# A change to a kernel

A Trainium2 kernel in raw Bass. Each change is traced through the code before it is run; then its result is given, and at the end why.

## The inputs

From the reference program:

~~~python
kernel_name = 'mk_adj_ffn_d4_adj_r2_48a1cf'
~~~

The reference program's inputs, by name, type and shape:

~~~text
x: float32 [64, 128, 128]
adj: int32 [64, 128, 128]
L0_gnn_W: float32 [128, 128]
L0_gnn_a: float32 [256, 1]
L0_ffn_gamma: float32 [128]
L0_ffn_beta: float32 [128]
L0_ffn_Wr: float32 [128, 8]
L0_ffn_br: float32 [8]
L0_ffn_W1: float32 [8, 128, 256]
L0_ffn_b1: float32 [8, 256]
L0_ffn_W2: float32 [8, 256, 128]
L0_ffn_b2: float32 [8, 128]
L1_gnn_W_q: float32 [128, 128]
L1_gnn_b_q: float32 [128]
L1_gnn_W_k: float32 [128, 128]
L1_gnn_b_k: float32 [128]
L1_gnn_W_v: float32 [128, 128]
L1_gnn_b_v: float32 [128]
L1_gnn_W_o: float32 [128, 128]
L1_gnn_b_o: float32 [128]
L1_gnn_dist_scale: float32 []
L1_ffn_Wr: float32 [128, 8]
L1_ffn_br: float32 [8]
L1_ffn_ln_g: float32 [8, 128]
L1_ffn_ln_b: float32 [8, 128]
L1_ffn_W1: float32 [8, 128, 512]
L1_ffn_b1: float32 [8, 512]
L1_ffn_W2: float32 [8, 512, 128]
L1_ffn_b2: float32 [8, 128]
L2_gnn_W_msg: float32 [128, 128]
L2_gnn_W_upd: float32 [128, 128]
L2_gnn_bias: float32 [128]
L2_ffn_W_fx: float32 [512, 128]
L2_ffn_b_fx: float32 [512]
L2_ffn_W_x: float32 [512, 128]
L2_ffn_b_x: float32 [512]
L2_ffn_W_slice: float32 [64, 64]
L2_ffn_b_slice: float32 [64]
L2_ffn_temperature: float32 [1, 8, 1, 1]
L2_ffn_hy_in_w: float32 [1168, 512]
L2_ffn_hy_conv_w: float32 [640, 3]
L2_ffn_hy_conv_b: float32 [640]
L2_ffn_hy_dt_bias: float32 [8]
L2_ffn_hy_A_log: float32 [8]
L2_ffn_hy_D: float32 [8]
L2_ffn_hy_fcD_w: float32 [8, 512]
L2_ffn_hy_norm_w: float32 [512]
L2_ffn_hy_out_w: float32 [512, 512]
L2_ffn_out_w: float32 [128, 512]
L2_ffn_out_b: float32 [128]
L3_gnn_a0: float32 [128, 1]
L3_gnn_a1: float32 [128, 1]
L3_gnn_a2: float32 [128, 1]
L3_gnn_a3: float32 [128, 1]
L3_gnn_bias: float32 [128]
L3_ffn_Wr: float32 [128, 8]
L3_ffn_W1s: float32 [128, 512]
L3_ffn_b1s: float32 [512]
L3_ffn_W2s: float32 [512, 128]
L3_ffn_b2s: float32 [128]
L3_ffn_W1p: float32 [8, 128, 512]
L3_ffn_b1p: float32 [8, 512]
L3_ffn_W2p: float32 [8, 512, 128]
L3_ffn_b2p: float32 [8, 128]
~~~

## The kernel

This version passes the check below. Parts that the changes do not touch are left out, as marked.

~~~python
from contextlib import ExitStack
import concourse.bass as bass
from concourse import mybir
ALU = mybir.AluOpType
ACT = mybir.ActivationFunctionType
F32 = mybir.dt.float32
F32R = mybir.dt.float32r
I32 = mybir.dt.int32
U32 = mybir.dt.uint32
AX_X = mybir.AxisListType.X
P = 128
GB = 4
# ... lines 13 to 242 left out
                adjacency(1, 1, 0)
                normalise(1)
                with dve.Fori(0, c.turns) as i:
                    for u in range(2):
                        g = i * 2 + u
                        penalty(g + 1)
                        adjacency(g + 2, u, i + 1)
                        normalise(g + 2, g + 1)
                        dve.wait_ge(exp_done.sem, exp_done.done(g))
                        dve.reciprocal(rden[:], den[u][:]).then_inc(inv_done.sem, 1)
                        dve.wait_ge(inv_done.sem, inv_done.done(g))
                        for b in range(GB):
                            last = dve.tensor_scalar(hs[u][:, b, :], h_bank[u][:, b * P:(b + 1) * P], rden[:, b:b + 1], None,
                                                     ALU.mult)
                        last.then_inc(hs_done.sem, 1)
                        scores(g + 1, 1 - u)
                        dve.wait_ge(gelu_done.sem, gelu_done.done(g))
                        dve.tensor_tensor(xg[:, g, :, :], xg[:, g, :, :], hp[:].rearrange("p (b f) -> p b f", b=GB), ALU.add)\
                            .then_inc(x_added.sem, 1)
                        dve.wait_ge(x_added.sem, x_added.done(g))
                        for b in range(GB):
                            dve.bn_stats(sg[:, g, b, :], xg[:, g, b, :])
            @block.tensor
            def _(pe):
                def turn(g, before=None):
                    pe.wait_ge(xn_ready.sem, xn_ready.done(g))
                    if before is not None:
                        pe.wait_ge(xT_copied.sem, xT_copied.done(before))
                        pe.wait_ge(pen_done.sem, pen_done.done(before))
                    for b in range(GB):
                        last = pe.transpose(turned[:, b * P:(b + 1) * P], xn[:, b, :], c.ident[:])
                    last.then_inc(xT_ready.sem, 1)
                    pe.wait_ge(adj_ready.sem, adj_ready.done(g))
                    for b in range(GB):
                        last = pe.transpose(turned_adj[:, b * P:(b + 1) * P], adj_f[:, b, :], c.ident[:])
                    last.then_inc(adjT_ready.sem, 1)
                def products(g, u, before=None):
                    pe.wait_ge(xT_copied.sem, xT_copied.done(g))
                    if before is not None:
                        pe.wait_ge(max_done.sem, max_done.done(before))
                    pe.matmul(s1_bank[:], wa1b[:], xT[:], start=True, stop=True)
                    for b in range(GB):
                        pe.matmul(s2_bank[:, b:b + 1], xT[:, b * P:(b + 1) * P], wa[:, 1:2], start=True, stop=True)
                    for b in range(GB):
                        last = pe.matmul(h_bank[u][:, b * P:(b + 1) * P], xT[:, b * P:(b + 1) * P], w[:], start=True, stop=True)
                    last.then_inc(products_ready.sem, 1)
                pe.wait_ge(loaded, 32)
                pe.transpose(turned[:, 0:P], w[:], c.ident[:]).then_inc(prepared, 1)
                pe.wait_ge(prepared, 2)
                pe.matmul(turned[:, 0:2], wT[:], a12[:], start=True, stop=True).then_inc(prepared, 1)
                pe.wait_ge(prepared, 5)
                turn(0)
                products(0, 0)
                turn(1, 0)
                with pe.Fori(0, c.turns) as i:
                    for u in range(2):
                        g = i * 2 + u
                        products(g + 1, 1 - u, g)
                        turn(g + 2, g + 1)
                        pe.wait_ge(hs_done.sem, hs_done.done(g))
                        for b in range(GB):
                            last = pe.matmul(out[:, b * P:(b + 1) * P], score[u][:, b, :], hs[u][:, b, :], start=True, stop=True)
                        last.then_inc(out_ready.sem, 1)
def experts(c, tag, hidden, w1, b1, w2, b2, wr, br=None, gain=None, shift=None, routed_gain=False, double=False,
            shared=None, out=None):
    nc = c.nc
    ch = hidden // P
    first = 1 if shared else 0
    ne = E + first
    nk = ne * ch
    xg, sg = c.grouped(c.x), c.grouped(c.stats)
    meang, rstdg, ratiog = c.grouped(c.mean), c.grouped(c.rstd), c.grouped(c.ratio)
    SLOTS = 4
    PROD1, GELU, SPLIT, PROD2, YCOPY = 5, 4, 4, 2, 1
    NORM, TURN, COPY, CUT, ROUTE, TOP, TANH, PROBS = 0, 2, 3, 5, 5, 7, 9, 10
    HI_BY_ACT = (1, 2, 3) if ch == 2 else (1, 3)
    LO_BY_POOL = (3,)
    assert nk % SLOTS == 0 and ch > YCOPY and PROBS < nk - PROD1
    with ExitStack() as ctx:
        sb = lambda name, shape, dt=F32: c.sb(f"{tag}_{name}", shape, dt, ctx)
# ... lines 323 to 329 stand in the diff
        wr_sb, br_row, br_all = sb("wr", [P, E]), sb("br_row", [1, E]), sb("br_all", [P, E])
        iota, iota_i = sb("iota", [P, GB, E]), sb("iota_i", [P, GB, E], I32)
        shift_wide = sb("shift_wide", [P, P])
        xn, xf = sb("xn", [P, GB, P]), sb("xf", [P, T])
        x_hi = [sb(f"x_hi{u}", [P, T], F32R) for u in range(2)]
        x_lo = [sb(f"x_lo{u}", [P, T], F32R) for u in range(2)]
        g_full = [sb(f"g_full{k}", [P, T]) for k in range(SLOTS)]
        g_hi = [sb(f"g_hi{k}", [P, T], F32R) for k in range(SLOTS)]
        g_lo = [sb(f"g_lo{k}", [P, T], F32R) for k in range(SLOTS)]
        yT = [sb(f"yT{k}", [P, T]) for k in range(2)]
        probs = [sb(f"probs{u}", [P, GB, E]) for u in range(2)]
        logit, top = sb("logit", [P, GB, E]), sb("top", [P, GB, E])
        where, wheref = sb("where", [P, GB, E], U32), sb("wheref", [P, GB, E])
        gap, half, pa, pb = sb("gap", [P, GB]), sb("half", [P, GB]), sb("pa", [P, GB]), sb("pb", [P, GB])
        is_a, is_b = sb("is_a", [P, GB, E]), sb("is_b", [P, GB, E])
        hid = [c.ps(f"{tag}_hid{k}", ctx) for k in range(SLOTS)]
        ysum = [c.ps(f"{tag}_ysum{k}", ctx) for k in range(2)]
        yback, misc = c.ps(f"{tag}_yback", ctx), c.ps(f"{tag}_misc", ctx)
        small_in, chain, powed, prep, made = sem("small_in"), sem("chain"), sem("powed"), sem("prep"), sem("made")
        raw_in = [sem(f"raw_in{k}") for k in range(RAW)]
        raw_hi, raw_lo, b1_sum = sem("raw_hi"), sem("raw_lo"), sem("b1_sum")
        stored = sem("stored")
        hid_ready = Count(sem("hid_ready"), nk)
        gelu_done = Count(sem("gelu_done"), nk, SLOTS)
        second = Count(sem("second"), nk, SLOTS)
        hi_done = [Count(sem(f"hi_done{k}"), nk // SLOTS) for k in range(SLOTS)]
        lo_done = [Count(sem(f"lo_done{k}"), nk // SLOTS, 1) for k in range(SLOTS)]
        y_copied, turned_back, added = Count(sem("y_copied"), ne, 2), Count(sem("turned_back"), ne, 2), Count(sem("added"), ne, 1)
        xn_ready, xf_ready, gap_ready, tanh_ready = (
            Count(sem(n), 1) for n in ("xn_ready", "xf_ready", "gap_ready", "tanh_ready"))
        xT_ready, logit_ready, x_split, top_ready = (
            Count(sem(n), k, 1) for n, k in (("xT_ready", 1), ("logit_ready", 1), ("x_split", 2), ("top_ready", 5)))
        route = Count(sem("route"), 8)
        small = [(b1_rows[first * ch:nk, :], b1.rearrange("e (c h) -> (e c) h", h=P)), (b2_rows[first:ne, :], b2), (wr_sb[:], wr)]
        if shared:
            small += [(b1_rows[0:ch, :], shared[1].rearrange("(c h) -> c h", h=P)),
                      (b2_rows[0:1, :], shared[3].rearrange("(o d) -> o d", o=1))]
        if br is not None:
            small += [(br_row[:], br.rearrange("(o e) -> o e", o=1))]
        if gain is not None:
            small += [(gain_rows[:], gain), (shift_rows[:], shift)]
        def source(k):
            e = k % ne
            if k < ne:
                w = shared[0] if e < first else w1[e - first]
                return w.rearrange("d (c h) -> d c h", h=P)
            w = shared[2] if e < first else w2[e - first]
            return w.rearrange("(c h) d -> h c d", h=P)
        with nc.Block() as block:
            @block.sync
            def _(sp):
                for dst, src in small:
                    sp.dma_start(dst, src).then_inc(small_in, 16)
                for k in range(2 * ne):
                    if k >= RAW:
                        sp.wait_ge(raw_lo, k - RAW + 1)
                        if gain is not None and k - RAW < ne:
                            sp.wait_ge(b1_sum, k - RAW + 1)
                    sp.dma_start(raw[k % RAW][:], source(k)).then_inc(raw_in[k % RAW], 16)
                if out is not None:
                    og = out.rearrange("(g b) n d -> g n b d", b=GB)
                    with sp.Fori(0, c.turns) as i:
                        for u in range(2):
                            g = i * 2 + u
                            sp.wait_ge(added.sem, added.done(g, ne - 1))
                            sp.dma_start(og[g], xg[:, g, :, :]).then_inc(stored, 16)
                    sp.wait_ge(stored, 16 * c.groups)
            @block.gpsimd
            def _(pool):
                pool.iota(iota_i[:], pattern=[[0, GB], [1, E]], base=0, channel_multiplier=0).then_inc(made, 1)
                ln_pool(c, pool, powed, double)
                def split(g, n):
                    k = n % SLOTS
                    if k in LO_BY_POOL:
                        pool.wait_ge(hi_done[k].sem, hi_done[k].done(g, n // SLOTS))
                        pool.tensor_tensor(g_lo[k][:], g_full[k][:], g_hi[k][:].bitcast(F32), ALU.subtract)\
                            .then_inc(lo_done[k].sem, 1)
                for n in range(SPLIT):
                    split(0, n)
                with pool.Fori(0, c.turns) as i:
                    for u in range(2):
                        for m in range(nk):
                            split(i * 2 + u, m + SPLIT)
            @block.scalar
            def _(act):
                act.sem_inc(gelu_done.sem, gelu_done.credit)
                act.sem_inc(y_copied.sem, y_copied.credit)
                def copy_xT(g):
                    act.wait_ge(xT_ready.sem, xT_ready.done(g))
                    act.wait_ge(x_split.sem, x_split.done(g, -1))
                    act.wait_ge(logit_ready.sem, logit_ready.done(g, -1))
                    act.activation(xf[:], misc[:], ACT.Copy).then_inc(xf_ready.sem, 1)
                def tanh(g):
                    act.wait_ge(gap_ready.sem, gap_ready.done(g))
                    act.activation(half[:], gap[:], ACT.Tanh, scale=0.5).then_inc(tanh_ready.sem, 1)
                def gelu(g, u, n):
                    act.wait_ge(hid_ready.sem, hid_ready.done(g, n))
                    k = n % SLOTS
                    act.wait_ge(lo_done[k].sem, lo_done[k].done(g, n // SLOTS - 1))
                    act.activation(g_full[k][:], hid[k][:], ACT.Gelu, bias=b1T[:, n % nk:n % nk + 1])\
                        .then_inc(gelu_done.sem, 1)
                    if k in HI_BY_ACT:
                        act.wait_ge(gelu_done.sem, gelu_done.done(g, n))
                        act.wait_ge(second.sem, second.done(g, n - SLOTS))
                        act.activation(g_hi[k][:], g_full[k][:], ACT.Copy).then_inc(hi_done[k].sem, 1)
                def copy_y(g, u, e):
                    k = (u * ne + e) % 2
                    act.wait_ge(second.sem, second.done(g, e * ch + ch - 1))
                    act.wait_ge(turned_back.sem, turned_back.done(g, e - 2))
                    act.activation(yT[k][:], ysum[k][:], ACT.Identity, bias=b2T[:, e:e + 1]).then_inc(y_copied.sem, 1)
                for k in range(2 * ne):
                    if k == RAW:
                        copy_xT(0)
                        tanh(0)
                    act.wait_ge(raw_in[k % RAW], 16 * (k // RAW + 1))
                    if k == 0:
                        act.wait_ge(prep, 2)
                    e = k % ne
                    dst = (w1h if k < ne else w2h)[:, e * ch:(e + 1) * ch, :]
                    scale = gainT[:, e - first:e - first + 1] if gain is not None and k < ne and e >= first else 1.0
                    act.activation(dst, raw[k % RAW][:], ACT.Copy, scale=scale).then_inc(raw_hi, 1)
                act.wait_ge(prep, 5)
                for n in range(GELU):
                    gelu(0, 0, n)
                with act.Fori(0, c.turns) as i:
                    for u in range(2):
                        g = i * 2 + u
                        for m in range(nk):
                            gelu(g, u, m + GELU)
                            if (m + YCOPY) % ch == ch - 1 and m + YCOPY < nk:
                                copy_y(g, u, (m + YCOPY) // ch)
                            if m == COPY:
                                copy_xT(g + 1)
                            if m == TANH:
                                tanh(g + 1)
            @block.vector
            def _(dve):
                ln = Chain(dve, chain)
                link = ln.link
                for k in range(SLOTS):
                    dve.sem_inc(lo_done[k].sem, lo_done[k].credit)
                dve.sem_inc(added.sem, added.credit)
                dve.sem_inc(x_split.sem, x_split.credit)
                dve.sem_inc(top_ready.sem, top_ready.credit)
                ln_dve(c, dve, ln, powed, double)
                def normalise(g):
                    dve.wait_ge(xT_ready.sem, xT_ready.done(g, -1))
                    for b in range(GB):
                        last = dve.tensor_scalar(xn[:, b, :], xg[:, g, b, :], meang[:, g, b:b + 1], rstdg[:, g, b:b + 1],
                                                 ALU.subtract, ALU.mult)
                    last.then_inc(xn_ready.sem, 1)
                def cut(g, u):
                    dve.wait_ge(xf_ready.sem, xf_ready.done(g))
                    dve.tensor_copy(x_hi[u][:], xf[:]).then_inc(x_split.sem, 1)
                    dve.wait_ge(x_split.sem, x_split.done(g, 0))
                    dve.tensor_tensor(x_lo[u][:], xf[:], x_hi[u][:].bitcast(F32), ALU.subtract).then_inc(x_split.sem, 1)
                def top_two(g):
                    dve.wait_ge(logit_ready.sem, logit_ready.done(g))
                    for b in range(GB):
                        scale = ratiog[:, g, b:b + 1] if double and not routed_gain else 1.0
                        last = dve.scalar_tensor_tensor(logit[:, b, :], misc[:, b * E:(b + 1) * E], scale, br_all[:],
                                                        ALU.mult, ALU.add)
                    last.then_inc(top_ready.sem, 1)
                    dve.wait_ge(top_ready.sem, top_ready.done(g, 0))
                    dve.memset(c.pace[:], 0.0)
                    for b in range(GB):
                        last = dve.max(top[:, b, :], logit[:, b, :])
                    last.then_inc(top_ready.sem, 1)
                    dve.wait_ge(top_ready.sem, top_ready.done(g, 1))
                    dve.tensor_tensor(gap[:], top[:, :, 0], top[:, :, 1], ALU.subtract).then_inc(gap_ready.sem, 1)
                    for b in range(GB):
                        last = dve.max_index(where[:, b, :], top[:, b, :], logit[:, b, :])
                    last.then_inc(top_ready.sem, 1)
                    dve.wait_ge(top_ready.sem, top_ready.done(g, 2))
                    dve.tensor_copy(wheref[:], where[:]).then_inc(top_ready.sem, 1)
                    dve.wait_ge(top_ready.sem, top_ready.done(g, 3))
                    wide = [P, GB, E]
                    dve.tensor_tensor(is_a[:], iota[:], wheref[:, :, 0:1].to_broadcast(wide), ALU.is_equal)
                    dve.tensor_tensor(is_b[:], iota[:], wheref[:, :, 1:2].to_broadcast(wide), ALU.is_equal)\
                        .then_inc(top_ready.sem, 1)
                def two_probs(g, u):
                    dve.wait_ge(tanh_ready.sem, tanh_ready.done(g))
                    wide = [P, GB, E]
                    dve.tensor_scalar(pa[:], half[:], 0.5, 0.5, ALU.mult, ALU.add)
                    dve.tensor_scalar(pb[:], half[:], -0.5, 0.5, ALU.mult, ALU.add).then_inc(route.sem, 1)
                    dve.wait_ge(route.sem, route.done(g, 0))
                    dve.tensor_tensor(is_a[:], is_a[:], pa[:].unsqueeze(2).to_broadcast(wide), ALU.mult)
                    dve.tensor_tensor(is_b[:], is_b[:], pb[:].unsqueeze(2).to_broadcast(wide), ALU.mult)\
                        .then_inc(route.sem, 1)
                    dve.wait_ge(route.sem, route.done(g, 1))
                    dve.tensor_tensor(probs[u][:], is_a[:], is_b[:], ALU.add).then_inc(route.sem, 6)
                def split(g, u, n):
                    k = n % SLOTS
                    if k not in HI_BY_ACT:
                        dve.wait_ge(gelu_done.sem, gelu_done.done(g, n))
                        dve.wait_ge(second.sem, second.done(g, n - SLOTS))
                        dve.tensor_copy(g_hi[k][:], g_full[k][:]).then_inc(hi_done[k].sem, 1)
                    if k not in LO_BY_POOL:
                        dve.wait_ge(hi_done[k].sem, hi_done[k].done(g, n // SLOTS))
                        dve.tensor_tensor(g_lo[k][:], g_full[k][:], g_hi[k][:].bitcast(F32), ALU.subtract)\
                            .then_inc(lo_done[k].sem, 1)
                def add(g, u, e):
                    dve.wait_ge(turned_back.sem, turned_back.done(g, e))
                    dve.wait_ge(added.sem, added.done(g, e - 1))
                    if e == first:
                        dve.wait_ge(route.sem, route.done(g, 7))
                    for b in range(GB):
                        p = 1.0 if e < first else probs[u][:, b, e - first:e - first + 1]
                        last = dve.scalar_tensor_tensor(xg[:, g, b, :], yback[:, b * P:(b + 1) * P], p, xg[:, g, b, :],
                                                        ALU.mult, ALU.add)
                    last.then_inc(added.sem, 1)
                dve.wait_ge(prep, 1)
                dve.wait_ge(made, 1)
                dve.tensor_copy(iota[:], iota_i[:])
                dve.tensor_copy(b2T[:], yback[:, 0:ne])
                if gain is not None:
                    dve.tensor_copy(gainT[:], hid[0][:, 0:E])
                    link(dve.tensor_copy(shiftT[:], hid[1][:, 0:E]))
                if routed_gain:
                    dve.tensor_scalar(shift_wide[:], c.ones[:], shiftT[:, 0:1], None, ALU.mult)
                if br is None:
                    dve.memset(br_all[:], 0.0)
                dve.drain().then_inc(prep, 1)
                dve.wait_ge(prep, 3)
                if br is not None:
                    dve.tensor_copy(br_all[:], hid[2][:, 0:E])
                if routed_gain:
                    dve.tensor_scalar(wr_sb[:], wr_sb[:], gainT[:, 0:1], None, ALU.mult)
                dve.drain().then_inc(prep, 1)
                for k in range(2 * ne):
                    if k == RAW:
                        normalise(0)
                        cut(0, 0)
                        top_two(0)
                        two_probs(0, 0)
                    e = k % ne
                    dst, hi = ((w[:, e * ch:(e + 1) * ch, :]) for w in ((w1l, w1h) if k < ne else (w2l, w2h)))
                    dve.wait_ge(raw_hi, k + 1)
                    if gain is not None and k < ne and e >= first:
                        ins = dve.scalar_tensor_tensor(dst, raw[k % RAW][:], gainT[:, e - first:e - first + 1],
                                                       hi.bitcast(F32), ALU.mult, ALU.subtract)
                    else:
                        ins = dve.tensor_tensor(dst, raw[k % RAW][:], hi.bitcast(F32), ALU.subtract)
                    ins.then_inc(raw_lo, 1)
                if gain is not None:
                    dve.wait_ge(b1_sum, ne)
                    link(dve.tensor_copy(b1T[:], ysum[1][:, 0:nk]))
                    dve.tensor_tensor(b1T[:], b1T[:], ysum[0][:, 0:nk], ALU.add).then_inc(prep, 1)
                else:
                    dve.tensor_copy(b1T[:], ysum[1][:, 0:nk]).then_inc(prep, 1)
                for n in range(SPLIT):
                    split(0, 0, n)
                with dve.Fori(0, c.turns) as i:
                    for u in range(2):
                        g = i * 2 + u
                        for m in range(nk):
                            split(g, u, m + SPLIT)
                            if m == NORM:
                                normalise(g + 1)
                            if m == CUT:
                                cut(g + 1, 1 - u)
                            if m == TOP:
                                top_two(g + 1)
                            if m == PROBS:
                                two_probs(g + 1, 1 - u)
                            if m % ch == ch - 1:
                                add(g, u, m // ch)
                        if out is None:
                            dve.wait_ge(added.sem, added.done(g, ne - 1))
                            for b in range(GB):
                                dve.bn_stats(sg[:, g, b, :], xg[:, g, b, :])
            @block.tensor
            def _(pe):
                pe.sem_inc(second.sem, second.credit)
                pe.sem_inc(turned_back.sem, turned_back.credit)
                pe.sem_inc(xT_ready.sem, xT_ready.credit)
                pe.sem_inc(logit_ready.sem, logit_ready.credit)
                def turn(g):
                    pe.wait_ge(xn_ready.sem, xn_ready.done(g))
                    pe.wait_ge(top_ready.sem, top_ready.done(g, -1))
                    for b in range(GB):
                        last = pe.transpose(misc[:, b * P:(b + 1) * P], xn[:, b, :], c.ident[:])
                    last.then_inc(xT_ready.sem, 1)
                def router(g):
                    pe.wait_ge(xf_ready.sem, xf_ready.done(g))
                    for b in range(GB):
                        last = pe.matmul(misc[:, b * E:(b + 1) * E], xf[:, b * P:(b + 1) * P], wr_sb[:], start=True, stop=True)
                    last.then_inc(logit_ready.sem, 1)
                def product(out, hi, lo, x, y, start, stop):
                    pe.matmul(out, hi, x, start=start, stop=False)
                    pe.matmul(out, hi, y, start=False, stop=False)
                    return pe.matmul(out, lo, x, start=False, stop=stop)
                def first_product(g, u, n):
                    k = n % SLOTS
                    if n % nk == 0:
                        pe.wait_ge(x_split.sem, x_split.done(g, 2 * (n // nk) + 1))
                    pe.wait_ge(gelu_done.sem, gelu_done.done(g, n - SLOTS))
                    v = (u + n // nk) % 2
                    product(hid[k][:], w1h[:, n % nk, :], w1l[:, n % nk, :], x_hi[v][:], x_lo[v][:], True, True)\
                        .then_inc(hid_ready.sem, 1)
                def second_product(g, u, n):
                    k = n % SLOTS
                    pe.wait_ge(lo_done[k].sem, lo_done[k].done(g, n // SLOTS))
                    e = n // ch
                    if n % ch == 0:
                        pe.wait_ge(y_copied.sem, y_copied.done(g, e - 2))
                    product(ysum[(u * ne + e) % 2][:], w2h[:, n % nk, :], w2l[:, n % nk, :], g_hi[k][:], g_lo[k][:],
                            n % ch == 0, n % ch == ch - 1).then_inc(second.sem, 1)
                def turn_back(g, u, e):
                    k = (u * ne + e) % 2
                    pe.wait_ge(y_copied.sem, y_copied.done(g, e))
                    pe.wait_ge(added.sem, added.done(g, e - 1))
                    for b in range(GB):
                        last = pe.transpose(yback[:, b * P:(b + 1) * P], yT[k][:, b * P:(b + 1) * P], c.ident[:])
                    last.then_inc(turned_back.sem, 1)
                pe.wait_ge(small_in, 16 * len(small))
                pe.transpose(ysum[1][:, 0:nk], b1_rows[:], c.ident[0:nk, 0:nk])
                last = pe.transpose(yback[:, 0:ne], b2_rows[:], c.ident[0:ne, 0:ne])
                if gain is not None:
                    pe.transpose(hid[0][:, 0:E], gain_rows[:], c.ident[0:E, 0:E])
                    last = pe.transpose(hid[1][:, 0:E], shift_rows[:], c.ident[0:E, 0:E])
                last.then_inc(prep, 1)
                pe.wait_ge(prep, 2)
                if br is not None:
                    last = pe.matmul(hid[2][:, 0:E], c.ones[0:1, :], br_row[:], start=True, stop=not routed_gain)
                    if routed_gain:
                        last = pe.matmul(hid[2][:, 0:E], shift_wide[:], wr_sb[:], start=False, stop=True)
                    last.then_inc(prep, 1)
                else:
                    pe.sem_inc(prep, 1)
                pe.wait_ge(prep, 4)
                if gain is not None:
                    for k in range(ne):
                        if k == RAW:
                            turn(0)
                            router(0)
                        pe.wait_ge(raw_in[k % RAW], 16 * (k // RAW + 1))
                        for j in range(ch):
                            last = pe.matmul(ysum[0][:, k * ch + j:k * ch + j + 1], raw[k % RAW][:, j, :], shiftT[:, k:k + 1],
                                             start=True, stop=True)
                        last.then_inc(b1_sum, 1)
                else:
                    turn(0)
                    router(0)
                pe.wait_ge(prep, 5)
                pe.wait_ge(raw_lo, 2 * ne)
                for n in range(PROD1):
                    first_product(0, 0, n)
                for n in range(PROD2):
                    second_product(0, 0, n)
                with pe.Fori(0, c.turns) as i:
                    for u in range(2):
                        g = i * 2 + u
                        for m in range(nk):
                            first_product(g, u, m + PROD1)
                            second_product(g, u, m + PROD2)
                            if m == TURN:
                                turn(g + 1)
                            if m == ROUTE:
                                router(g + 1)
                            if m % ch == ch - 1:
                                turn_back(g, u, m // ch)
                if PROD2 % ch:
                    pe.matmul(ysum[0][:], w2h[:, 0, :], g_hi[0][:], start=False, stop=True)
def l0_experts(c):
    io = c.io
    row = lambda v: v.rearrange("(o d) -> o d", o=1).to_broadcast([E, P])
    experts(c, "e0", 256, io["L0_ffn_W1"], io["L0_ffn_b1"], io["L0_ffn_W2"], io["L0_ffn_b2"], io["L0_ffn_Wr"],
            br=io["L0_ffn_br"], gain=row(io["L0_ffn_gamma"]), shift=row(io["L0_ffn_beta"]), routed_gain=True, double=True)
def l1_experts(c):
    io = c.io
    experts(c, "e1", 512, io["L1_ffn_W1"], io["L1_ffn_b1"], io["L1_ffn_W2"], io["L1_ffn_b2"], io["L1_ffn_Wr"],
            br=io["L1_ffn_br"], gain=io["L1_ffn_ln_g"], shift=io["L1_ffn_ln_b"], double=True)
def l3_experts(c):
    io = c.io
    experts(c, "e3", 512, io["L3_ffn_W1p"], io["L3_ffn_b1p"], io["L3_ffn_W2p"], io["L3_ffn_b2p"], io["L3_ffn_Wr"],
            shared=(io["L3_ffn_W1s"], io["L3_ffn_b1s"], io["L3_ffn_W2s"], io["L3_ffn_b2s"]), out=io["out"])
HEADS = 8
DK = P // HEADS
def head_attention(c):
    nc, io = c.nc, c.io
    xg, sg = c.grouped(c.x), c.grouped(c.stats)
    meang, rstdg = c.grouped(c.mean), c.grouped(c.rstd)
    adjg = io["adj"].rearrange("(g b) i j -> g i b j", b=GB)
    row = lambda v: v.rearrange("(o d) -> o d", o=1)
    with ExitStack() as ctx:
        sb = lambda name, shape, dt=F32: c.sb("ha_" + name, shape, dt, ctx)
        sem = lambda name: c.sem("ha_" + name)
        w = {k: sb("w" + k, [P, P]) for k in "qkvo"}
        bias_rows, biasT, biasq4 = sb("bias_rows", [4, P]), sb("biasT", [P, 4]), sb("biasq4", [P, 1])
        bo_row, bv_col, ds, nds = sb("bo_row", [1, P]), sb("bv_col", [P, 1]), sb("ds", [1, 1]), sb("nds", [P, 1])
        head = sb("head", [P, HEADS])
        adj_i = [sb(f"adj_i{u}", [P, GB, P], I32) for u in range(2)]
        pen = [sb(f"pen{u}", [P, GB, P]) for u in range(2)]
        qT = [sb(f"qT{u}", [P, T]) for u in range(2)]
        km = [sb(f"km{u}", [P, HEADS, T]) for u in range(2)]
        va = [sb(f"va{u}", [P, GB, HEADS, DK + 1]) for u in range(2)]
        xn, xT, kT, oT = sb("xn", [P, GB, P]), sb("xT", [P, T]), sb("kT", [P, T]), sb("oT", [P, T])
        sc = [sb(f"sc{k}", [P, HEADS, P]) for k in range(2)]
        mx = [sb(f"mx{k}", [P, HEADS]) for k in range(2)]
        pT = [sb(f"pT{k}", [P, HEADS, P]) for k in range(2)]
        rd, on = sb("rd", [P, HEADS, 1]), sb("on", [P, HEADS, DK])
        scores = [c.ps(f"ha_scores{k}", ctx, (P, HEADS, P)) for k in range(2)]
        turned_w = c.ps("ha_turned_w", ctx, (P, HEADS, P))
        out, misc = c.ps("ha_out", ctx), c.ps("ha_misc", ctx)
        heads_o = out[:, 0:HEADS * (DK + 1)].rearrange("p (h d) -> p h d", h=HEADS)
        turned_o = out[:, 2 * P:3 * P]
        loaded, chain, powed, prep, head_made = (sem(n) for n in ("loaded", "chain", "powed", "prep", "head_made"))
        adj_in = [sem(f"adj_in{u}") for u in range(2)]
        score_ready, masked, max_done, sub_done, exp_done, wT_ready, wT_copied, o_ready, inv_done, on_done, oT_ready = (
            Count(sem(n), GB) for n in ("score_ready", "masked", "max_done", "sub_done", "exp_done", "wT_ready",
                                        "wT_copied", "o_ready", "inv_done", "on_done", "oT_ready"))
        oT_copied = Count(sem("oT_copied"), GB, 1)
        xn_ready, xT_ready, xT_copied, k_ready, k_copied, q_ready, q_copied, v_ready, v_copied, y_ready = (
            Count(sem(n), 1) for n in ("xn_ready", "xT_ready", "xT_copied", "k_ready", "k_copied", "q_ready", "q_copied",
                                       "v_ready", "v_copied", "y_ready"))
        far, pen_done, km_low, km_high = (Count(sem(n), 1) for n in ("far", "pen_done", "km_low", "km_high"))
# ... lines 747 to 1288 left out
def slices(c):
# ... lines 1290 to 1295 left out
    with ExitStack() as ctx:
# ... lines 1297 to 1335 left out
        with ExitStack() as ctx2:
            sb2 = lambda name, shape, dt=F32: c.sb("sw_" + name, shape, dt, ctx2)
            RAW = 4
            rows = [sb2(f"rows{k}", [P, CK * P]) for k in range(RAW)]
            rows_in = [sem(f"rows_in{k}") for k in range(RAW)]
# ... lines 1341 to 1366 left out
            with nc.Block() as block:
                @block.sync
                def _(sp):
                    for k, (src, n, _) in enumerate(cols):
                        if k == RAW:
                            for small_dst, small_src in smalls:
                                sp.dma_start(small_dst, small_src, allow_slow_non_contiguous=True).then_inc(small_in, 16)
                        if k >= RAW:
                            sp.wait_ge(rows_up, k - RAW + 1)
                        dst = rows[k % RAW][0:n, :]
                        if len(src.shape) == 3:
                            dst = dst.rearrange("p (j d) -> p j d", d=P)
                        sp.dma_start(dst, src).then_inc(rows_in[k % RAW], 16)
# ... lines 1380 to 1443 left out
                def _(pe):
                    for k, (_, n, _) in enumerate(cols):
                        pe.wait_ge(rows_in[k % RAW], 16 * (k // RAW + 1))
                        if k >= 2:
                            pe.wait_ge(rows_read, k - 1)
                        for j in range(CK):
                            last = pe.transpose(bank[k % 2][:, j * P:j * P + n], rows[k % RAW][0:n, j * P:(j + 1) * P], c.ident[0:n, 0:n])
# ... lines 1451 to 1996 left out
~~~

## The check

Each version is built for the chip and then run in the instruction-level simulator with its race detector on. The run must end, and the outputs must be finite and agree with the reference within bounds. A version can fail by a data race, a semaphore race, a deadlock, NaN or inf, wrong values, a read of memory that it has not written, or a refusal by the build. The simulator fills memory that was never written with NaN and refuses most reads of bytes that still belong to an earlier tile.

## Change 1, to the kernel above

~~~diff
--- before.py
+++ after.py
@@ -323,7 +323,7 @@
         sem = lambda name: c.sem(f"{tag}_{name}")
         w1h, w1l = sb("w1_hi", [P, nk, P], F32R), sb("w1_lo", [P, nk, P], F32R)
         w2h, w2l = sb("w2_hi", [P, nk, P], F32R), sb("w2_lo", [P, nk, P], F32R)
-        RAW = 4
+        RAW = 8
         raw = [sb(f"raw{k}", [P, ch, P]) for k in range(RAW)]
         b1_rows, b2_rows, gain_rows, shift_rows = sb("b1_rows", [nk, P]), sb("b2_rows", [ne, P]), sb("gain_rows", [E, P]), sb("shift_rows", [E, P])
         b1T, b2T, gainT, shiftT = sb("b1T", [P, nk]), sb("b2T", [P, ne]), sb("gainT", [P, E]), sb("shiftT", [P, E])
~~~

### Trace

1. The diff has one hunk, inside `experts`: `RAW = 4` becomes `RAW = 8`. It touches the list `raw` (tiles `[P, ch, P]`), the semaphores `raw_in[k]`, the slot index `k % RAW`, the count `16 * (k // RAW + 1)`, the reuse guard `k >= RAW`, and every `if k == RAW:` in the scalar, vector and tensor blocks. The other `RAW = 4` in `slices` is a separate local name and is unchanged.

2. Numbers first. `dve.max(top[:, b, :], logit[:, b, :])` fills a row of `E` columns, and `max_index` fills another. The Trainium skill describes Max8 as eight comparators, so a row of eight fits `E` = 8. The assertion `PROBS < nk - PROD1` with `ch` = 2 needs `nk` > 15, and `E` = 8 gives `nk` = 16, which meets it. The line giving `E` is left out. For `l0_experts` and `l1_experts`, `shared` is None, so `first` = 0 and `ne` = 8. For `l3_experts`, `ne` = 9.

3. Space. Each layer adds four tiles of `ch`·128·4 bytes: 4 KiB per partition at `ch` = 2, 8 KiB at `ch` = 4. For `e1` the four weight tensors take 4 × 16 KiB = 64 KiB, `raw` takes 16 KiB, and the `[P, T]` tiles take about 40 KiB with `T` = 512. `c.x` and the other shared tensors are not printed, so the total cannot be formed. Four more semaphores per layer are small against the 256 on the core, of which some are reserved.

4. Does slot reuse in the load loop still hold? At k = 0..7 sync loads slots 0..7 with no wait. At k = 8 it waits `raw_lo` >= 1, and for a layer with gain k - RAW = 0 < `ne`, so `b1_sum` >= 1 too. At k = 15 it waits for 8 of each. The readers of slot k are ACT (`raw_hi`), DVE (which waits `raw_hi` k + 1 and then increments `raw_lo`) and PE (`b1_sum`). The load at k = 8 overwrites slot 0 only after all three have finished. In this loop the reuse guards close that question.

5. Do the `raw_in` values match? For k = 8, slot 0 gets its second 16 and ACT waits 16·(8//8+1) = 32. For k = 3, slot 3 is awaited at 16. Each slot has its own semaphore, so these agree.

6. Now the startup hooks. ACT runs `for k in range(2 * ne)`, 0..15 for `e0`, and at k = 8 calls `copy_xT(0)` and `tanh(0)`. DVE over the same range at k = 8 calls `normalise(0)`, `cut(0, 0)`, `top_two(0)`, `two_probs(0, 0)`. PE, however, with gain runs `for k in range(ne):` with `if k == RAW: turn(0); router(0)`. That range is 0..7. Does k ever equal 8? No; under the old value, k = 4 did. The `else` branch holding an unconditional `turn(0)` serves only a layer without gain. So for `e0` PE never issues the first turn or router at that place.

7. Could a later call supply it? After this loop PE does `pe.wait_ge(prep, 5)`. The fifth increment comes from DVE on `b1T`, after DVE's whole load loop. `turn(g + 1)` comes only inside the Fori, later still, and with g = 0 it is `turn(1)`.

8. Follow `e0`. PE finishes k = 0..7, `b1_sum` = 8, then stands at `prep` >= 5 with `prep` = 4. ACT does k = 0..7, `raw_hi` = 8, then at k = 8 `copy_xT(0)` waits `xT_ready.done(0)`. `xT_ready` holds only its credit from `pe.sem_inc(xT_ready.sem, xT_ready.credit)`; the use of `done(g, -1)` for the previous turn shows `done(0)` lies above that credit. DVE does its k = 0..7, `raw_lo` = 8, then `normalise(0)` passes on the credit and increments `xn_ready`. `cut(0, 0)` waits `xf_ready.done(0)`, which only ACT's `copy_xT` raises. The cycle is PE on DVE (`prep`), DVE on ACT (`xf_ready`), ACT on PE (`xT_ready`).

9. Sync is no way out: it issues loads up to k = 15, since `raw_lo` and `b1_sum` both reach 8, and then ends. Pool stops in `split(0, 3)` on `hi_done[3]`. `e1` has the same `ne` and the same fault. In `e3`, `gain` is None, so `turn(0)` is issued unconditionally and k = 8 < 18 fires on the other engines; that layer alone would run.

10. Weighing: the lost `turn(0)` occurs on every schedule, because the Python condition is never true when `ne` = `RAW` = 8. Only a space refusal could come earlier, and the printed lines do not show one. The forecast is a hang in the first `experts` layer with gain.

Verdict before the run: it deadlocks (chance of passing: 3 in 100).

### Result

The version deadlocked.

~~~text
DeadlockException: Deadlock detected!
simulate(): machine quiescent with 18 timeline(s) still parked — deadlock:
  core 0 I-1026: parked on SemWait { wait: SyncWait { sync_type: semaphore, id: 142, ant_name: Some("e0_xT_ready"), wait_mode: sem_ge_imm, wait_value: Some(2), wait_reg: None }, receive_overhead_ns: 4 }
  core 0 I-1525: parked on SemWait { wait: SyncWait { sync_type: semaphore, id: 139, ant_name: Some("e0_xf_ready"), wait_mode: sem_ge_imm, wait_value: Some(1), wait_reg: None }, receive_overhead_ns: 7 }
  core 0 I-2203: parked on SemWait { wait: SyncWait { sync_type: semaphore, id: 110, ant_name: Some("e0_prep"), wait_mode: sem_ge_imm, wait_value: Some(5), wait_reg: None }, receive_overhead_ns: 12 }
[cut]
~~~

## Trying a fix

Steps 6 and 8 found it: `e0_xT_ready` stays at its credit of 1 under a wait for 2, `e0_xf_ready` at 0 under 1, `e0_prep` at 4 under 5. PE must issue `turn(0)` and `router(0)` before its wait for 5, whatever `RAW` is. The list is cut.

~~~diff
--- before.py
+++ after.py
@@ -661,7 +661,4 @@
                 if gain is not None:
                     for k in range(ne):
-                        if k == RAW:
-                            turn(0)
-                            router(0)
                         pe.wait_ge(raw_in[k % RAW], 16 * (k // RAW + 1))
                         for j in range(ch):
@@ -669,7 +666,6 @@
                                              start=True, stop=True)
                         last.then_inc(b1_sum, 1)
-                else:
-                    turn(0)
-                    router(0)
+                turn(0)
+                router(0)
                 pe.wait_ge(prep, 5)
                 pe.wait_ge(raw_lo, 2 * ne)
~~~

After its eight `b1_sum` increments PE turns and routes group 0. ACT and DVE reach their hooks at k = 8, needing only loads 0 to 7, so `xn_ready`, `xT_ready`, `xf_ready` and `logit_ready` follow in order. These PE writes go to `misc`, not to the `ysum` banks that hold the bias sums. `e3` keeps its order. The first run got past the build, so space looks settled; a fault in later layers that the hang hid remains possible. Chance of passing: 93 in 100.

The patched version passed the check.

The patched version passed, as forecast, so no later layer hid a second fault in this check; it was not run on a chip. The patch cures the fault and keeps `RAW` = 8. It gives up the original interleaving: group 0 is now turned and routed after all eight bias sums. ACT and DVE keep `if k == RAW:` inside `range(2 * ne)`, the place to mend should `RAW` reach 2·`ne`. Neither hunk was tested alone.

## Why change 1 failed

The rule comes from the code: a wait needs an emitted increment, so hooks on different engines that feed one another must all be emitted. The one changed constant drives three of them, and a Python test that is never true emits nothing on its engine. In the original passing kernel `RAW` = 4 lay inside `range(ne)`, the shortest of the loops, and that protected these lines.

A chip would hang as well: the Trainium skill's hang guide names unsatisfiable semaphore waits as a cause (not run on a chip).

The trace in hindsight. The forecast was right. Step 6 decided it, by comparing `for k in range(ne):` on PE with the range of the other engines; steps 7 and 8 closed the ring. Step 2 inferred `E` = 8, since its line is left out; the missing turn in the message fits that value. Step 3 could not form the space total; the patched version keeps `RAW` = 8 and passes, so space is settled for the build. The pass also supports steps 4 and 5 in the simulator. That `e1` shares the fault and that `e3` would run unpatched was not run separately.

To carry over. When a slot count is changed, find every other use of that constant, and check that the work behind each equality test on a loop index is still emitted, on every engine, before any wait that depends on it.
